# A change to a kernel

A Trainium2 kernel in raw Bass. Each change is traced through the code before it is run; then its result is given, and at the end why.

## The inputs

From the reference program:

~~~python
kernel_name = 'mk_early_fusion_d2_tok_img1024_r4_f9e221'
~~~

The reference program's inputs, by name, type and shape:

~~~text
x: float32 [64, 3, 96, 96]
txt: float32 [64, 32, 256]
L0_tok_W: float32 [256, 768]
L0_tok_b: float32 [256]
L0_tok_cls_token: float32 [1, 1, 256]
L0_tok_pos_embed: float32 [1, 37, 256]
L0_attn_Wk: float32 [256, 256]
L0_attn_bk: float32 [256]
L0_attn_Wq: float32 [256, 256]
L0_attn_bq: float32 [256]
L0_attn_Wv: float32 [256, 256]
L0_attn_bv: float32 [256]
L0_attn_Wp: float32 [256, 256]
L0_attn_bp: float32 [256]
L0_ffn_W1: float32 [1024, 256]
L0_ffn_b1: float32 [1024]
L0_ffn_W2: float32 [256, 1024]
L0_ffn_b2: float32 [256]
L1_attn_B_w: float32 [128, 256]
L1_attn_C_w: float32 [256, 128]
L1_attn_log_A: float32 [128]
L1_attn_D_param: float32 [256]
L1_ffn_router_w: float32 [256, 8]
L1_ffn_w0_kernel: float32 [8, 256, 1368]
L1_ffn_w1_kernel: float32 [8, 256, 1368]
L1_ffn_wo_kernel: float32 [8, 1368, 256]
~~~

## The kernel

This version passes the check below. Parts that the changes do not touch are left out, as marked.

~~~python
from contextlib import ExitStack
import concourse.bass as bass
from concourse import mybir
F32 = mybir.dt.float32
F32R = mybir.dt.float32r
BF16 = mybir.dt.bfloat16
U32 = mybir.dt.uint32
ALU = mybir.AluOpType
ACT = mybir.ActivationFunctionType
AX = mybir.AxisListType.X
P = 128
B = 64
NPATCH = 36
NTXT = 32
L = 1 + NPATCH + NTXT
D = 256
KD = D // P
NTOK = B * L
SEQ = 4
T = SEQ * L
NCH = B // SEQ
TT = 92
TPC = T // TT
NTILE = NTOK // TT
G = 8
TPG = NTILE // G
GSEQ = B // G
PD = 768
KP = PD // P
GP = GSEQ * NPATCH
F = 1024
KF = F // P
NS = 128
E = 8
CAP = 140
H = 1368
HT = [(i * P, min(P, H - i * P)) for i in range(-(-H // P))]
NH = len(HT)
SLOTS = G * CAP
# ... lines 40 to 43 left out
NROW = E * SLOTS
ROW = D + 1 + E
BIG = 65536.0
# ... lines 47 to 55 left out
def fixed(c):
    return isinstance(c, int)
def fusion_kernel(nc, patches, txt, cls, pos0, pos, tok_b, w_patch, w_k, w_q, w_vT, w_p, b_k, b_q, b_v, b_p,
# ... lines 59 to 61 left out
    with ctx:
        def sem(name):
            return ctx.enter_context(nc.semaphore(name))
        def sbuf(stack, name, shape, dt=F32):
            return stack.enter_context(nc.sbuf_tensor(name, shape, dt))
        xrows = nc.dram_tensor("xrows", (NROW, ROW), F32).ap()
        idt = sbuf(ctx, "idt", [P, P])
        wst = sbuf(ctx, "wst", [P, 2 * KD, H])
        wost = sbuf(ctx, "wost", [P, NH, D])
        pre = ExitStack()
        h = sbuf(pre, "h", [TT, NTILE, D])
        xt = sbuf(pre, "xt", [TT, TPC, D])
        xhi = [sbuf(pre, f"xhi{u}", [P, KD, T], F32R) for u in range(2)]
        xlo = [sbuf(pre, f"xlo{u}", [P, KD, T], F32R) for u in range(2)]
        oT = sbuf(pre, "oT", [P, KD, T])
        st = sbuf(pre, "st", [TT, TPC, 6])
        mv = sbuf(pre, "mv", [TT, TPC, 2])
        ve = sbuf(pre, "ve", [TT, TPC])
# ... lines 80 to 88 stand in the diff
        clo = sbuf(pre, "clo", [P, D], F32R)
        dmat = sbuf(pre, "dmat", [P, KD, P])
        dhi = sbuf(pre, "dhi", [P, KD, P], F32R)
        dlo = sbuf(pre, "dlo", [P, KD, P], F32R)
        at = sbuf(pre, "at", [P, L])
# ... lines 94 to 105 left out
        wr = sbuf(pre, "wr", [P, KD, E])
        base = sbuf(pre, "base", [TT, G, 2 * E])
        rev = sbuf(pre, "rev", [TT, E])
        upf = sbuf(pre, "upf", [TT, TT])
        up = sbuf(pre, "up", [TT, TT], BF16)
# ... lines 111 to 116 stand in the diff
        qlo = sbuf(layers, "qlo", [P, KD, D], F32R)
        vhi = sbuf(layers, "vhi", [P, KD, D], F32R)
        vlo = sbuf(layers, "vlo", [P, KD, D], F32R)
        bvx = sbuf(layers, "bvx", [P, KD, L])
        bvp = sbuf(layers, "bvp", [L, D])
# ... lines 122 to 143 left out
        wm = sbuf(layers, "wm", [L, T])
        wa = sbuf(layers, "wa", [L, T])
        we = sbuf(layers, "we", [L, T])
        wl = sbuf(layers, "wl", [L, T])
        wp = [sbuf(layers, f"wp{u}", [L, T]) for u in range(2)]
# ... lines 149 to 171 stand in the diff
        wlo = sbuf(ctx, "wlo", [P, 2 * KD, H], F32R)
        wohi = sbuf(ctx, "wohi", [P, NH, D], F32R)
        wolo = sbuf(ctx, "wolo", [P, NH, D], F32R)
# ... lines 175 to 184 left out
        def psum(name):
            return ctx.enter_context(nc.psum_tensor(name, [P, 1024], F32))
        X, O, S, R = psum("X"), psum("O"), psum("S"), psum("R")
        def banks(t, n, m=P):
            return t[0:m, :].rearrange("p (k n) -> p k n", k=2)[:, :, 0:n]
        def tok3(t):
            return t[0:TT, 0:TPC * D].rearrange("p (t n) -> p t n", t=TPC)
        quarter = [S[:, 0:512], S[:, 512:1024], R[:, 0:512], R[:, 512:1024]]
        names = """first_loaded loaded patch0 patch1 txt0 txt1 set_hi set_gam set_dve set_act set_pe set_pool zero_ready quant passed
        wp_hi wp_lo ehi_done elo_done e_ps e_emb e_txt e_tr e_h
        bn_done mv_done ve_done rstd_done xn_done xT_done hi_done lo_done
# ... lines 196 to 202 stand in the diff
        patch_loaded, txt_loaded, row_loaded = [s["patch0"], s["patch1"]], [s["txt0"], s["txt1"]], [s["row0"], s["row1"], s["row2"]]
        block = ctx.enter_context(nc.Block())
        def stand_alone(e):
            e.sem_inc(s["passed"], 1)
        def chunks(e, body, n):
            body(0, 0, True, False)
            body(1, 1, False, False)
            with e.Fori(1, n // 2 - 1) as i:
                body(i * 2, 0, False, False)
# ... lines 212 to 217 stand in the diff
        wflat = wst[:].rearrange("p a n -> p (a n)")
        oflat = wost[:].rearrange("p a n -> p (a n)")
        def wst_view(n, at_, k):
            return wst[:].rearrange("p a n -> p (a n)")[:, at_:at_ + n].rearrange("p (k n) -> p k n", k=k)
        wp_st = wst_view(KP * D, 0, KP)
        k_st, q_st, v_st, p_st = (wst_view(KD * D, KP * D + i * KD * D, KD) for i in range(4))
        c_st = wflat[:, 3584:3584 + D]
        b_st = wst_view(KD * NS, 3840, KD)
# ... lines 226 to 233 stand in the diff
            one = bass.ds(e, 1)
            for i, w in enumerate((w0, w1)):
                sp.dma_start(wst[:, i * KD:(i + 1) * KD, :],
                             w[one].rearrange("e (k p) h -> (e p) k h", p=P)).then_inc(s["w_load"], 16)
            full = NH - 1
            sp.dma_start(wost[:, 0:full, :],
                         wo[one, 0:full * P, :].rearrange("e (t p) n -> (e p) t n", p=P)).then_inc(s["wo_load"], 16)
            sp.dma_start(wost[0:HT[-1][1], full, :],
                         wo[one, full * P:H, :].rearrange("e p n -> (e p) n")).then_inc(s["wo_load"], 16)
# ... lines 243 to 251 left out
        def _(sp):
# ... lines 253 to 263 left out
            ):
                sp.dma_start(dst, src).then_inc(s["loaded"], 16)
            sp.dma_start(rev[:], revno).then_inc(s["loaded"], 16)
            sp.dma_start(upf[:], upper).then_inc(s["loaded"], 16)
            sp.dma_start(tno[:], tokno).then_inc(s["loaded"], 16)
            with sp.Fori(1, G // 2) as i:
                for u in range(2):
                    one = bass.ds(i * 2 + u, 1)
                    sp.wait_ge(s["elo_done"], i * 2 + (u - 1))
                    sp.dma_start(pst[u][:], patches[one].rearrange("a p b n -> (a p) b n")).then_inc(patch_loaded[u], 16)
                    sp.wait_ge(s["e_txt"], i * 2 + (u - 1))
                    sp.dma_start(tst[u], txt[one].rearrange("a p k b n -> (a p) k b n")).then_inc(txt_loaded[u], 16)
            sp.wait_ge(s["zero_ready"], 2)
            sp.dma_start(xrows.rearrange("(p a) n -> p a n", p=P),
                         zrow.unsqueeze(1).to_broadcast([P, NROW // P, ROW])).then_inc(s["xz_done"], 16)
# ... lines 279 to 288 stand in the diff
                sp.wait_ge(s["w_lo"], e * NH + NH)
                sp.wait_ge(s["wo_lo"], e * NH + NH)
                load_expert(sp, e + 1)
                for j in range(NJ):
# ... lines 293 to 299 stand in the diff
                i = nc.vector.bn_stats(st[:, t, :], tiles(h, c)[:, t, :])
            i.then_inc(s["bn_done"], 1)
            dve.wait_ge(s["bn_done"], n + 1)
            stand_alone(dve)
            for t in range(TPC):
                i = nc.vector.bn_aggr(mv[:, t, :], st[:, t, :])
            i.then_inc(s["mv_done"], 1)
        def ln_rstd(pool, n):
            pool.wait_ge(s["mv_done"], n + 1)
            nc.gpsimd.tensor_tensor(ve[:], mv[:, :, 1], epst[:], ALU.add).then_inc(s["ve_done"], 1)
            pool.wait_ge(s["ve_done"], n + 1)
            nc.gpsimd.tensor_tensor(rstd[:], ve[:], mhalf[:], ALU.pow).then_inc(s["rstd_done"], 1)
        def ln_norm(dve, n, c):
            dve.wait_ge(s["rstd_done"], n + 1)
# ... lines 314 to 319 left out
        def ln_transpose(pe, n):
            pe.wait_ge(s["xn_done"], n + 1)
            for t in range(TPC):
                for k in range(KD):
                    i = nc.tensor.transpose(banks(X, T)[:, k, t * TT:(t + 1) * TT], xt[:, t, k * P:(k + 1) * P],
                                            idt[0:TT, 0:TT])
            i.then_inc(s["xT_done"], 1)
# ... lines 327 to 331 left out
            nc.vector.tensor_tensor(xlo[u][:], banks(X, T), xhi[u][:].bitcast(F32), ALU.subtract).then_inc(s["lo_done"], 1)
        def add_back(dve, r, c):
            dve.wait_ge(s["res_tr"], r + 1)
            nc.vector.tensor_tensor(tiles(h, c), tiles(h, c), tok3(X), ALU.add).then_inc(s["res_added"], 1)
        def back_transpose(pe, r, n):
            pe.wait_ge(s["res_sb"], r + 1)
            pe.wait_ge(s["lo_done"], n + 1)
            for t in range(TPC):
                for k in range(KD):
                    i = nc.tensor.transpose(tok3(X)[:, t, k * P:(k + 1) * P], oT[:, k, t * TT:(t + 1) * TT], idt[:])
            i.then_inc(s["res_tr"], 1)
        def mm3(o, ahi, alo, xh, xl, start, stop):
            nc.tensor.matmul(o, ahi, xh, start=start, stop=False)
            nc.tensor.matmul(o, ahi, xl, start=False, stop=False)
            return nc.tensor.matmul(o, alo, xh, start=False, stop=stop)
        @block.tensor
        def _(pe):
# ... lines 349 to 400 left out
            def attention(c, u, first, last):
# ... lines 402 to 429 left out
                for b in range(SEQ):
                    bs = slice(b * L, (b + 1) * L)
# ... lines 432 to 448 left out
            def ffn(c, u, first, last):
# ... lines 450 to 469 left out
                if last:
                    for f in range(KF):
                        down(c, f)
                        if f == 0:
                            pe.wait_ge(s["res_added"], NCH + c - 1)
                            back_transpose(pe, NCH + c - 1, n + 1)
                    pe.wait_ge(s["res_added"], NCH + c)
                    back_transpose(pe, NCH + c, n + 1)
            chunks(pe, ffn, NCH)
            def ssm_out(c, u):
                pe.wait_ge(s["s_lo"], c + 1)
                pe.wait_ge(s["res_sb"], 2 * NCH + c)
                for m in range(KD):
                    ms = slice(m * P, (m + 1) * P)
                    o = banks(O, T)[:, m, :]
# ... lines 485 to 550 stand in the diff
                    pe.wait_ge(s["gx_lo"], e * NJ + j)
                n = CHUNKS[j][1]
                for t, (a0, a) in enumerate(slot_tiles(n)):
                    for k in range(KD):
# ... lines 555 to 561 stand in the diff
                for j, (_, n) in enumerate(CHUNKS):
                    q = e * NJ + j
                    pe.wait_ge(s["gx_lo"], q + 1)
                    for i, (h0, hn) in enumerate(HT):
# ... lines 566 to 568 left out
                        for w in range(2):
                            for k in range(KD):
                                ins = mm3(banks((S, R)[i % 2], n, hn)[:, w, :], whi[:, w * KD + k, h0:h0 + hn],
                                          wlo[:, w * KD + k, h0:h0 + hn], gxhi[j][:, k, 0:n], gxlo[j][:, k, 0:n],
                                          k == 0, k == KD - 1)
                        ins.then_inc(s["up_ps"], 1)
# ... lines 575 to 578 left out
                    for t, (a0, a) in enumerate(slot_tiles(n)):
                        pe.wait_ge(s["y_sb"], q * ST + (ST, ST - 1, ST + 1)[t])
                        o = O[0:a, (t % 2) * 512:(t % 2) * 512 + D]
                        for i, (h0, hn) in enumerate(HT):
# ... lines 583 to 589 left out
                            ins = nc.tensor.matmul(o, ll, wohi[0:hn, i, :], start=False, stop=i == NH - 1)
# ... lines 591 to 595 left out
        def _(act):
# ... lines 597 to 626 left out
            def result(r, src_done, count, bias):
                act.wait_ge(src_done, count)
                if not (fixed(r) and r == 0):
                    act.wait_ge(s["res_tr"], r)
                if bias is None:
                    i = nc.scalar.activation(oT[:], banks(O, T), ACT.Copy)
                else:
                    for m in range(KD):
                        i = nc.scalar.activation(oT[:, m, :], banks(O, T)[:, m, :], ACT.Identity, bias=bias[:, m:m + 1])
                i.then_inc(s["res_sb"], 1)
# ... lines 637 to 659 left out
            def ffn(c, u, first, last):
# ... lines 661 to 663 left out
                for f in range(KF):
                    act.wait_ge(s["f_ps"], c * KF + f + 1)
                    if f >= 4 or not first:
                        act.wait_ge(s["f_split"], c * KF + f - 3)
                    nc.scalar.activation(rf[f % 4][:], quarter[f % 4][:, 0:T], ACT.Relu, bias=b1t[:, f:f + 1])
                    if not first:
                        act.wait_ge(s["f_down"], (c - 1) * KF + f + 1)
                    nc.scalar.activation(hhi[:, f, :], quarter[f % 4][:, 0:T], ACT.Relu,
                                         bias=b1t[:, f:f + 1]).then_inc(s["f_relu"], 1)
                    if f == 1:
                        ln_hi(act, n + 1, 1 - u)
                if last:
# ... lines 676 to 721 stand in the diff
                split_w(0, i)
            act.wait_ge(s["gx_ps"], 1)
            nc.scalar.activation(gxhi[0][:, :, 0:CHUNKS[0][1]], banks(X, CHUNKS[0][1]), ACT.Copy).then_inc(s["gx_hi"], 1)
            def expert(e, last):
                for j, (_, n) in enumerate(CHUNKS):
                    q = e * NJ + j
                    def hidden_hi(i):
                        hn = HT[i][1]
                        act.wait_ge(s["hm_done"], q * NH + i + 1 + NH)
                        nc.scalar.activation(mhi[0:hn, i, 0:n], hm[i % 2][0:hn, 0:n], ACT.Copy).then_inc(s["mhi_done"], 1)
# ... lines 732 to 749 left out
                    if not (last and j == NJ - 1):
                        nn = CHUNKS[(j + 1) % NJ][1]
                        act.wait_ge(s["gx_ps"], q + 2)
                        nc.scalar.activation(gxhi[(j + 1) % NJ][:, :, 0:nn], banks(X, nn), ACT.Copy).then_inc(s["gx_hi"], 1)
                    for t, (a0, a) in enumerate(slot_tiles(n)):
# ... lines 755 to 757 left out
                        nc.scalar.activation(ys[t][0:a, :], O[0:a, (t % 2) * 512:(t % 2) * 512 + D], ACT.Copy,
                                             scale=gate[j][0:a, t:t + 1]).then_inc(s["y_sb"], 1)
            with act.Fori(0, E - 1) as e:
                expert(e, False)
            expert(E - 1, True)
        @block.vector
# ... lines 764 to 769 stand in the diff
            nc.vector.tensor_tensor(clst[:], clst[:], pos0t[:], ALU.add).then_inc(s["quant"], 1)
            nc.vector.tensor_tensor(posb[:], posb[:], tokbt[:].unsqueeze(2).to_broadcast([P, KD, NPATCH]),
                                    ALU.add).then_inc(s["quant"], 1)
# ... lines 773 to 777 left out
            nc.vector.tensor_tensor(wplo[:], wp_st, wphi[:].bitcast(F32), ALU.subtract).then_inc(s["wp_lo"], 1)
            def embed(g, u, first, last):
                def place_patches(g, u):
# ... lines 781 to 783 left out
                    for k in range(KD):
                        src = (S, R)[u][:, k * 512:k * 512 + GP].rearrange("p (b n) -> p b n", b=GSEQ)
# ... lines 786 to 806 left out
            for i, (w, wq) in enumerate(((w1st[:], w1q), (w2_st, w2q))):
# ... lines 808 to 811 left out
                ins = nc.vector.tensor_scalar(wq[:], w, -1.0, None, ALU.max)
# ... lines 813 to 815 left out
            for lo, src, hi in ((klo, k_st, khi), (qlo, q_st, qhi), (blo, b_st, bhi), (dlo, dmat[:], dhi),
                                (clo, c_st, chi), (vlo, banks(S, D), vhi)):
                ins = nc.vector.tensor_tensor(lo[:], src, hi[:].bitcast(F32), ALU.subtract)
# ... lines 819 to 866 left out
            def ffn(c, u, first, last):
                n = c + NCH
                def split(f):
                    dve.wait_ge(s["f_relu"], c * KF + f + 1)
                    nc.vector.tensor_tensor(hlo[:, f, :], rf[f % 4][:], hhi[:, f, :].bitcast(F32),
                                            ALU.subtract).then_inc(s["f_split"], 1)
# ... lines 873 to 881 left out
                if not (fixed(c) and c < 2):
                    add_back(dve, NCH + c - 2, c - 2)
                split(6)
                split(7)
                if last:
# ... lines 887 to 978 stand in the diff
                a, last = slot_tiles(CHUNKS[j][1])[0][1], slot_tiles(CHUNKS[j][1])[2][1]
                for n, ts in ((a, slice(0, 2)), (last, slice(2, 3))):
                    nc.vector.tensor_copy(tix[j][0:n, ts], gr[j][0:n, ts, D])
                    i = nc.vector.tensor_copy(gate[j][0:n, ts].unsqueeze(2), gr[j][0:n, ts, bass.ds(e + D + 1, 1)])
                i.then_inc(s["meta"], 1)
            def gx_split(j, q):
                n = CHUNKS[j][1]
                dve.wait_ge(s["gx_hi"], q + 1)
                nc.vector.tensor_tensor(gxlo[j][:, :, 0:n], banks(X, n), gxhi[j][:, :, 0:n].bitcast(F32),
                                        ALU.subtract).then_inc(s["gx_lo"], 1)
# ... lines 989 to 1025 left out
            with dve.Fori(0, E - 1) as e:
                expert(e, False)
            expert(E - 1, True)
        @block.gpsimd
        def _(pool):
# ... lines 1031 to 1037 stand in the diff
                    pool.wait_ge(s["e_tr"], g * 2 - 2)
                stand_alone(pool)
                for k in range(KD):
                    i = nc.gpsimd.tensor_copy(emb[u][:, k, :, 1 + NPATCH:], tst[u][:, k])
# ... lines 1042 to 1058 stand in the diff
                        r = (e * NJ + j) * ST + t
                        pool.wait_ge(s["y_sb"], r + 1 + ST)
                        stand_alone(pool)
                        pool.indirect_dma_start(out=out, out_offset=bass.IndirectOffsetOnAxis(tix[j][0:a, t:t + 1], 0),
                                                in_=ys[t][0:a, :], in_offset=None, bounds_check=NTOK - 1,
                                                oob_is_err=False, compute_op=ALU.add).then_inc(s["added"], 16)
# ... lines 1065 to 1115 left out
~~~

## The check

Each version is built for the chip and then run in the instruction-level simulator with its race detector on. The run must end, and the outputs must be finite and agree with the reference within bounds. A version can fail by a data race, a semaphore race, a deadlock, NaN or inf, wrong values, a read of memory that it has not written, or a refusal by the build. The simulator fills memory that was never written with NaN and refuses most reads of bytes that still belong to an earlier tile.

## Change 1, to the kernel above

~~~diff
--- before.py
+++ after.py
@@ -80,9 +80,7 @@
         rstd = sbuf(pre, "rstd", [TT, TPC])
         mhalf = sbuf(pre, "mhalf", [TT, TPC])
         epst = sbuf(pre, "epst", [TT, TPC])
-        w1st = sbuf(pre, "w1st", [P, KD, F])
-        w1q = sbuf(pre, "w1q", [P, KD, F], F32R)
-        w2q = sbuf(pre, "w2q", [P, KF, D], F32R)
+        mone = sbuf(pre, "mone", [TT, TPC])
         bhi = sbuf(pre, "bhi", [P, KD, NS], F32R)
         blo = sbuf(pre, "blo", [P, KD, NS], F32R)
         chi = sbuf(pre, "chi", [P, D], F32R)
@@ -111,6 +109,9 @@
         ones = sbuf(pre, "ones", [TT, TT], BF16)
         tno = sbuf(pre, "tno", [TT, NTILE])
         layers = ExitStack()
+        w1st = sbuf(layers, "w1st", [P, KD, F])
+        w1q = sbuf(layers, "w1q", [P, KD, F], F32R)
+        w2q = sbuf(layers, "w2q", [P, KF, D], F32R)
         khi = sbuf(layers, "khi", [P, KD, D], F32R)
         klo = sbuf(layers, "klo", [P, KD, D], F32R)
         qhi = sbuf(layers, "qhi", [P, KD, D], F32R)
@@ -149,23 +150,29 @@
         hhi = sbuf(layers, "hhi", [P, KF, T], F32R)
         hlo = sbuf(layers, "hlo", [P, KF, T], F32R)
         rf = [sbuf(layers, f"rf{i}", [P, T]) for i in range(4)]
-        hs = [sbuf(layers, f"hs{u}", [P, T]) for u in range(2)]
-        shi = [sbuf(layers, f"shi{u}", [P, T], F32R) for u in range(2)]
-        slo = [sbuf(layers, f"slo{u}", [P, T], F32R) for u in range(2)]
         layers.close()
+        hs = [sbuf(pre, f"hs{u}", [P, T]) for u in range(2)]
+        shi = [sbuf(pre, f"shi{u}", [P, T], F32R) for u in range(2)]
+        slo = [sbuf(pre, f"slo{u}", [P, T], F32R) for u in range(2)]
         rows = sbuf(pre, "rows", [TT, NTILE, ROW])
+        rxt = sbuf(pre, "rxt", [TT, TPC, D])
+        rst = sbuf(pre, "rst", [TT, TPC, 6])
+        rmv = sbuf(pre, "rmv", [TT, TPC, 2])
+        rve = sbuf(pre, "rve", [TT, TPC])
+        rrstd = sbuf(pre, "rrstd", [TT, TPC])
+        rmn = sbuf(pre, "rmn", [TT, TPC])
+        rnb = sbuf(pre, "rnb", [TT, TPC])
         xf = [sbuf(pre, f"xf{u}", [P, KD, T]) for u in range(2)]
-        lgT = [sbuf(pre, f"lgT{u}", [E, T]) for u in range(2)]
-        lg = sbuf(pre, "lg", [TT, NTILE, E])
-        r8 = [sbuf(pre, f"r8{i}", [TT, NTILE, E]) for i in range(3)]
-        m16 = sbuf(pre, "m16", [TT, NTILE, 2 * E], BF16)
-        p16 = sbuf(pre, "p16", [TT, NTILE, 2 * E])
-        k16 = sbuf(pre, "k16", [TT, NTILE, 2 * E])
-        q16 = sbuf(pre, "q16", [TT, NTILE, 2 * E])
-        cnt = sbuf(pre, "cnt", [TT, G, E])
-        r1 = [sbuf(pre, f"r1{i}", [TT, NTILE]) for i in range(3)]
-        top = sbuf(pre, "top", [TT, NTILE, 2])
-        t2 = [sbuf(pre, f"t2{i}", [TT, NTILE, 2]) for i in range(4)]
+        lg = sbuf(pre, "lg", [TT, TPG, E])
+        r8 = [sbuf(pre, f"r8{i}", [TT, TPG, E]) for i in range(3)]
+        m16 = sbuf(pre, "m16", [TT, TPG, 2 * E], BF16)
+        p16 = sbuf(pre, "p16", [TT, TPG, 2 * E])
+        k16 = sbuf(pre, "k16", [TT, TPG, 2 * E])
+        q16 = sbuf(pre, "q16", [TT, TPG, 2 * E])
+        cnt = sbuf(pre, "cnt", [TT, 1, E])
+        r1 = [sbuf(pre, f"r1{i}", [TT, TPG]) for i in range(3)]
+        top = sbuf(pre, "top", [TT, TPG, 2])
+        t2 = [sbuf(pre, f"t2{i}", [TT, TPG, 2]) for i in range(4)]
         slot = sbuf(pre, "slot", [TT, NTILE, 2], U32)
         pre.close()
         whi = sbuf(ctx, "whi", [P, 2 * KD, H], F32R)
@@ -196,7 +203,8 @@
         k_ps q_ps v_ps zk_done zq_done rot_k rot_q kR_done qR_done v_done w_ps wm_done wa_done we_done wl_done
         wp_done ao_ps f_ps f_relu f_split f_down s_ps s_scan s_hi s_lo so_ps
         res_sb res_tr res_added
-        h_out rx_done lgt_ps lgt_sb lg_ps lg_sb rt rt_act rt_pe scattered xz_done
+        h_out rbn_done rmv_done rve_done rrs_done rmn_done rnb_done rxn_done rows_done rxT_done rx_done
+        lg_ps lg_taken tno_done rt rt_act rt_pe scattered xz_done
         w_load wo_load w_hi w_lo wo_hi wo_lo row0 row1 row2 gx_ps gx_hi gx_lo meta
         up_ps gl_done hm_done mhi_done mlo_done y_ps y_sb added settled""".split()
         s = {n: sem(n) for n in names}
@@ -212,6 +220,19 @@
                 body(i * 2 + 1, 1, False, False)
             body(n - 2, 0, False, False)
             body(n - 1, 1, False, True)
+        ROUTE, SCATTER, END = 6, 8, NCH + 6
+        def pipeline(e, body, first, end):
+            for c in range(first):
+                body(c, c % 2, c // 2)
+            with e.Fori(first // 2, NCH // 2 - 1) as i:
+                body(i * 2, 0, i)
+                body(i * 2 + 1, 1, i)
+            for c in range(NCH - 2, end):
+                body(c, c % 2, c // 2)
+        def live(c, lag):
+            return not fixed(c) or 0 <= c - lag < NCH
+        def live_group(i, lag):
+            return not fixed(i) or 0 <= i - lag < G
         def tiles(a, c, n=TPC):
             return a[:, c * n:(c + 1) * n, :] if fixed(c) else a[:, bass.ds(c * n, n), :]
         N_FIRST, N_LOADED = 6, 24
@@ -226,8 +247,11 @@
         w2_st = oflat[:, 0:KF * D].rearrange("p (k n) -> p k n", k=KF)
         zrow = wflat[:, 4096:4096 + ROW]
         tst = [wflat[:, 4400 + u * 512:4912 + u * 512].rearrange("p (k b n) -> p k b n", k=KD, b=GSEQ) for u in range(2)]
-        before = [t[0:TT, 0:NTILE * E].rearrange("p (t e) -> p t e", e=2 * E) for t in (O, S)]
-        RT_CHOICES, RT_ALL = 16, 32
+        state_ps = S[:, 0:T]
+        logit_ps = S[0:TT, 512:512 + TPC * E].rearrange("p (t e) -> p t e", t=TPC)
+        before = S[0:TT, 640:640 + TPG * 2 * E].rearrange("p (t e) -> p t e", e=2 * E)
+        counts = S[0:TT, 768:768 + E]
+        RT_CHOICES, RT_TAKEN, RT_ALL = 16, 18, 30
         def pair8(a):
             return a[:].rearrange("p t (c e) -> p t c e", c=2)
         def load_expert(sp, e):
@@ -279,10 +303,12 @@
             sp.wait_ge(s["xz_done"], 16)
             sp.wait_ge(s["set_dve"], 3)
             load_expert(sp, 0)
-            sp.wait_ge(s["res_added"], 3 * NCH)
-            sp.dma_start(out.rearrange("(t p) n -> p t n", p=TT), h[:]).then_inc(s["h_out"], 16)
+            with sp.Fori(0, NCH) as c:
+                sp.wait_ge(s["res_added"], c + (2 * NCH + 1))
+                sp.dma_start(out.rearrange("(t p) n -> p t n", p=TT)[:, bass.ds(c * TPC, TPC), :],
+                             tiles(h, c)).then_inc(s["h_out"], 16)
             sp.wait_ge(s["scattered"], 16 * 2 * NTILE)
-            sp.wait_ge(s["h_out"], 16)
+            sp.wait_ge(s["h_out"], 16 * NCH)
             for j in range(NJ):
                 load_rows(sp, 0, j)
             with sp.Fori(0, E - 1) as e:
@@ -293,7 +319,7 @@
                     sp.wait_ge(s["gx_ps"], e * NJ + j + 1)
                     sp.wait_ge(s["meta"], e * NJ + j + 1)
                     load_rows(sp, e + 1, j)
-            sp.wait_ge(s["h_out"], 16)
+            sp.wait_ge(s["h_out"], 16 * NCH)
             sp.wait_ge(s["added"], 16 * ST * NJ * E)
         def ln_stats(dve, n, c):
             for t in range(TPC):
@@ -485,66 +511,64 @@
                     mm3(o, chi[:, ms], clo[:, ms], shi[u][:], slo[u][:], True, False)
                     i = mm3(o, dhi[:, m, :], dlo[:, m, :], xhi[u][:, m, :], xlo[u][:, m, :], False, True)
                 i.then_inc(s["so_ps"], 1)
-            def ssm(c, u, first, last):
-                n = c + 2 * NCH
-                early = fixed(c) and c < 2
-                pe.wait_ge(s["lo_done"], n + 1)
-                if not early:
-                    pe.wait_ge(s["s_scan"], c - 1)
-                for k in range(KD):
-                    i = mm3(quarter[u][:, 0:T], bhi[:, k, :], blo[:, k, :], xhi[u][:, k, :], xlo[u][:, k, :],
-                            k == 0, k == KD - 1)
-                i.then_inc(s["s_ps"], 1)
-                if not first:
-                    ssm_out(c - 1, 1 - u)
-                if not last:
-                    pe.wait_ge(s["res_added"], 2 * NCH if early else 2 * NCH + c - 2)
-                    ln_transpose(pe, n + 1)
-                if not early:
-                    back_transpose(pe, 2 * NCH + c - 2, n if last else n + 1)
-                if last:
-                    ssm_out(c, u)
-                    for k in (c - 1, c):
-                        pe.wait_ge(s["res_added"], 2 * NCH + k)
-                        back_transpose(pe, 2 * NCH + k, n)
-            chunks(pe, ssm, NCH)
-            pe.wait_ge(s["res_added"], 3 * NCH)
+            def router_transpose(c):
+                pe.wait_ge(s["rxn_done"], c + 1)
+                if not (fixed(c) and c == 0):
+                    pe.wait_ge(s["rx_done"], c)
+                for t in range(TPC):
+                    for k in range(KD):
+                        i = nc.tensor.transpose(banks(R, T)[:, k, t * TT:(t + 1) * TT], rxt[:, t, k * P:(k + 1) * P],
+                                                idt[0:TT, 0:TT])
+                i.then_inc(s["rxT_done"], 1)
             def logits(c, u):
                 pe.wait_ge(s["rx_done"], c + 1)
-                for k in range(KD):
-                    i = nc.tensor.matmul(quarter[u][0:E, 0:T], wr[:, k, :], xf[u][:, k, :],
-                                         start=k == 0, stop=k == KD - 1)
-                i.then_inc(s["lgt_ps"], 1)
-                pe.wait_ge(s["lgt_sb"], c + 1)
-                if not (fixed(c) and c < 2):
-                    pe.wait_ge(s["lg_sb"], c - 1)
-                stand_alone(pe)
+                if not (fixed(c) and c == 0):
+                    pe.wait_ge(s["lg_taken"], c)
                 for t in range(TPC):
-                    o = R[0:TT, u * 512 + t * E:u * 512 + (t + 1) * E]
-                    i = nc.tensor.transpose(o, lgT[u][:, t * TT:(t + 1) * TT], idt[0:E, 0:E])
+                    for k in range(KD):
+                        i = nc.tensor.matmul(logit_ps[:, t, :], xf[u][:, k, t * TT:(t + 1) * TT], wr[:, k, :],
+                                             start=k == 0, stop=k == KD - 1)
                 i.then_inc(s["lg_ps"], 1)
-            def router(c, u, first, last):
-                if not first:
-                    pe.wait_ge(s["rx_done"], c)
-                ln_transpose(pe, c + 3 * NCH)
-                if not first:
-                    logits(c - 1, 1 - u)
-                if last:
-                    logits(c, u)
-            chunks(pe, router, NCH)
-            pe.wait_ge(s["rt"], RT_CHOICES)
-            for g in range(G):
-                mg = m16[:, g * TPG:(g + 1) * TPG, :]
-                gb = before[g // 4][:, (g % 4) * TPG:(g % 4 + 1) * TPG, :]
-                nc.tensor.matmul(gb, up[:], mg, start=True, stop=False)
+            def count_tokens(g):
+                pe.wait_ge(s["rt"], g * RT_ALL + RT_CHOICES)
+                nc.tensor.matmul(before, up[:], m16[:], start=True, stop=False)
                 for t in range(TPG - 1):
                     n = TPG - 1 - t
-                    nc.tensor.matmul(gb[:, t + 1:, :], ones[:], mg[:, t:t + 1, :].to_broadcast([TT, n, 2 * E]),
+                    nc.tensor.matmul(before[:, t + 1:, :], ones[:], m16[:, t:t + 1, :].to_broadcast([TT, n, 2 * E]),
                                      start=False, stop=t == TPG - 2)
                 for t in range(TPG):
-                    i = nc.tensor.matmul(X[0:TT, g * E:(g + 1) * E], ones[:], mg[:, t, 0:E],
-                                         start=t == 0, stop=t == TPG - 1)
-            i.then_inc(s["rt_pe"], 1)
+                    i = nc.tensor.matmul(counts, ones[:], m16[:, t, 0:E], start=t == 0, stop=t == TPG - 1)
+                i.then_inc(s["rt_pe"], 1)
+            def ssm(c, u, half):
+                n = c + 2 * NCH
+                if live(c, 0):
+                    pe.wait_ge(s["lo_done"], n + 1)
+                    if not (fixed(c) and c == 0):
+                        pe.wait_ge(s["s_scan"], c)
+                    for k in range(KD):
+                        i = mm3(state_ps, bhi[:, k, :], blo[:, k, :], xhi[u][:, k, :], xlo[u][:, k, :],
+                                k == 0, k == KD - 1)
+                    i.then_inc(s["s_ps"], 1)
+                if live(c, 1):
+                    ssm_out(c - 1, 1 - u)
+                if u == 1 and live_group(half, ROUTE // 2):
+                    if live(c, 5):
+                        pe.wait_ge(s["lg_taken"], c - 4)
+                    count_tokens(half - ROUTE // 2)
+                if live(c, -1):
+                    pe.wait_ge(s["res_added"], 2 * NCH if fixed(c) and c < 2 else 2 * NCH + c - 2)
+                    ln_transpose(pe, n + 1)
+                if live(c, 2):
+                    if not live(c, -1):
+                        pe.wait_ge(s["res_added"], 2 * NCH + c - 2)
+                    back_transpose(pe, 2 * NCH + c - 2, n + 1 if live(c, -1) else 3 * NCH - 1)
+                if live(c, 3):
+                    router_transpose(c - 3)
+                if live(c, 4):
+                    if u == 1 and live_group(half, ROUTE // 2):
+                        pe.wait_ge(s["rt"], (half - ROUTE // 2) * RT_ALL + RT_TAKEN)
+                    logits(c - 4, u)
+            pipeline(pe, ssm, ROUTE, END)
             def gx_transpose(e, j, first):
                 pe.wait_ge(row_loaded[j], e * 32 + 32)
                 if not first:
@@ -555,7 +579,7 @@
                         i = nc.tensor.transpose(banks(X, n)[:, k, a0:a0 + a], gr[j][0:a, t, k * P:(k + 1) * P],
                                                 idt[0:a, 0:a])
                 i.then_inc(s["gx_ps"], 1)
-            pe.wait_ge(s["rt"], RT_ALL)
+            pe.wait_ge(s["rt"], G * RT_ALL)
             pe.sem_inc(s["y_ps"], 1)
             gx_transpose(0, 0, True)
             def expert(e, last):
@@ -676,46 +700,42 @@
                     result(NCH + c - 1, s["f_down"], c * KF, b2t)
                     result(NCH + c, s["f_down"], (c + 1) * KF, b2t)
             chunks(act, ffn, NCH)
-            def ssm(c, u, first, last):
+            def ssm(c, u, half):
                 n = c + 2 * NCH
-                early = fixed(c) and c < 2
-                act.wait_ge(s["s_scan"], c + 1)
-                if not early:
-                    act.wait_ge(s["so_ps"], c - 1)
-                nc.scalar.activation(shi[u][:], hs[u][:], ACT.Copy).then_inc(s["s_hi"], 1)
-                if not last:
+                if live(c, 0):
+                    act.wait_ge(s["s_scan"], c + 1)
+                    if not (fixed(c) and c < 2):
+                        act.wait_ge(s["so_ps"], c - 1)
+                    nc.scalar.activation(shi[u][:], hs[u][:], ACT.Copy).then_inc(s["s_hi"], 1)
+                if live(c, -1):
                     ln_hi(act, n + 1, 1 - u)
-                if not first:
+                if live(c, 4):
+                    act.wait_ge(s["rxT_done"], c - 3)
+                    if not (fixed(c) and c < 6):
+                        act.wait_ge(s["lg_ps"], c - 5)
+                    nc.scalar.activation(xf[u][:], banks(R, T), ACT.Copy).then_inc(s["rx_done"], 1)
+                if live(c, 1):
                     result(2 * NCH + c - 1, s["so_ps"], c, None)
-                if last:
-                    result(2 * NCH + c, s["so_ps"], c + 1, None)
-            chunks(act, ssm, NCH)
-            def router(c, u, first, last):
-                def logits_out(c, u):
-                    act.wait_ge(s["lgt_ps"], c + 1)
-                    if not (fixed(c) and c < 2):
-                        act.wait_ge(s["lg_ps"], c - 1)
-                    nc.scalar.activation(lgT[u][:], quarter[u][0:E, 0:T], ACT.Copy).then_inc(s["lgt_sb"], 1)
-                    act.wait_ge(s["lg_ps"], c + 1)
-                    nc.scalar.activation(tiles(lg, c), R[0:TT, u * 512:u * 512 + TPC * E].rearrange(
-                        "p (t e) -> p t e", t=TPC), ACT.Copy).then_inc(s["lg_sb"], 1)
-                act.wait_ge(s["xT_done"], c + 3 * NCH + 1)
-                if not (fixed(c) and c < 2):
-                    act.wait_ge(s["lgt_ps"], c - 1)
-                nc.scalar.activation(xf[u][:], banks(X, T), ACT.Copy).then_inc(s["rx_done"], 1)
-                if not first:
-                    logits_out(c - 1, 1 - u)
-                if last:
-                    logits_out(c, u)
-            chunks(act, router, NCH)
-            act.wait_ge(s["rt"], 2)
-            nc.scalar.activation(r8[1][:], r8[0][:], ACT.Exp).then_inc(s["rt_act"], 1)
+                if u == 0 and live_group(half, ROUTE // 2):
+                    g = half - ROUTE // 2
+                    act.wait_ge(s["rt"], g * RT_ALL + 2)
+                    nc.scalar.activation(r8[1][:], r8[0][:], ACT.Exp).then_inc(s["rt_act"], 1)
+                if live(c, 3):
+                    act.wait_ge(s["rnb_done"], c - 2)
+                    if not (fixed(c) and c == 3):
+                        act.wait_ge(s["rxT_done"], c - 3)
+                    for dst, done in ((rxt[:], s["rxn_done"]), (tiles(rows, c - 3)[:, :, 0:D], s["rows_done"])):
+                        for t in range(TPC):
+                            i = nc.scalar.activation(dst[:, t, :], tiles(h, c - 3)[:, t, :], ACT.Identity,
+                                                     scale=rrstd[:, t:t + 1], bias=rnb[:, t:t + 1])
+                        i.then_inc(done, 1)
+            pipeline(act, ssm, ROUTE, END)
             def split_w(e, i, a=0):
                 h0, hn = HT[i]
                 nc.scalar.activation(whi[:, :, h0:h0 + hn], wst[:, :, h0:h0 + hn], ACT.Copy).then_inc(s["w_hi"], 1)
             act.wait_ge(s["scattered"], 16 * 2 * NTILE)
-            act.wait_ge(s["h_out"], 16)
-            act.wait_ge(s["rt"], RT_ALL)
+            act.wait_ge(s["h_out"], 16 * NCH)
+            act.wait_ge(s["rt"], G * RT_ALL)
             act.sem_inc(s["y_sb"], ST)
             act.wait_ge(s["w_load"], 32)
             for i in range(NH):
@@ -764,6 +784,7 @@
         def _(dve):
             nc.vector.memset(mhalf[:], -0.5).then_inc(s["set_pool"], 1)
             nc.vector.memset(epst[:], EPS).then_inc(s["set_pool"], 1)
+            nc.vector.memset(mone[:], -1.0).then_inc(s["set_pool"], 1)
             nc.vector.memset(onesf[:], 1.0).then_inc(s["set_pool"], 1)
             nc.vector.memset(ones[:], 1.0).then_inc(s["set_pool"], 1)
             dve.wait_ge(s["first_loaded"], 16 * N_FIRST)
@@ -887,92 +908,103 @@
                     add_back(dve, NCH + c - 1, c - 1)
                     add_back(dve, NCH + c, c)
             chunks(dve, ffn, NCH)
-            def ssm(c, u, first, last):
+            V = nc.vector
+            full = [TT, TPG, E]
+            def step(g, k, ins, after=None):
+                ins.then_inc(s["rt"], 1)
+                dve.wait_ge(s["rt"], g * RT_ALL + (k if after is None else after))
+                return k + 1
+            def less_max(g):
+                k = step(g, 1, V.tensor_reduce(r1[0][:], lg[:], AX, ALU.max))
+                step(g, k, V.tensor_tensor(r8[0][:], lg[:], r1[0][:].unsqueeze(2).to_broadcast(full), ALU.subtract))
+            def choose(g):
+                dve.wait_ge(s["rt_act"], g + 1)
+                k = step(g, 3, V.tensor_reduce(r1[1][:], r8[1][:], AX, ALU.add))
+                k = step(g, k, V.reciprocal(r1[2][:], r1[1][:]))
+                k = step(g, k, V.tensor_tensor(r8[0][:], r8[1][:], r1[2][:].unsqueeze(2).to_broadcast(full), ALU.mult))
+                for choice in range(2):
+                    src = r8[0] if choice == 0 else r8[2]
+                    best, m = top[:, :, choice:choice + 1], m16[:, :, choice * E:(choice + 1) * E]
+                    k = step(g, k, V.tensor_reduce(top[:, :, choice], src[:], AX, ALU.max))
+                    k = step(g, k, V.tensor_tensor(r8[1][:], src[:], best.to_broadcast(full), ALU.is_equal))
+                    k = step(g, k, V.tensor_tensor(r8[1][:], r8[1][:], rev[:].unsqueeze(1).to_broadcast(full), ALU.mult))
+                    k = step(g, k, V.tensor_reduce(r1[0][:], r8[1][:], AX, ALU.max))
+                    k = step(g, k, V.tensor_tensor(m, r8[1][:], r1[0][:].unsqueeze(2).to_broadcast(full), ALU.is_equal))
+                    if choice == 0:
+                        k = step(g, k, V.scalar_tensor_tensor(r8[2][:], m, 0.0, r8[0][:], ALU.is_equal, ALU.mult))
+                assert k == RT_CHOICES + 1
+            def take_counts(g):
+                dve.wait_ge(s["rt_pe"], g + 1)
+                k = step(g, RT_CHOICES + 1, V.tensor_scalar(cnt[:, 0, :], counts, float(CAP), None, ALU.min))
+                step(g, k, V.tensor_copy(p16[:], before))
+            def place(g):
+                one = slice(g, g + 1) if fixed(g) else bass.ds(g, 1)
+                k = RT_TAKEN + 1
+                second = p16[:, :, E:]
+                k = step(g, k, V.tensor_tensor(second, second, cnt[:].to_broadcast(full), ALU.add))
+                k = step(g, k, V.scalar_tensor_tensor(k16[:], p16[:], float(CAP), m16[:], ALU.is_lt, ALU.mult), k - 1)
+                k = step(g, k, V.tensor_tensor(q16[:], p16[:], base[:, one, :].to_broadcast([TT, TPG, 2 * E]), ALU.add), k - 1)
+                k = step(g, k, V.tensor_reduce(t2[0][:], pair8(k16), AX, ALU.add), k - 1)
+                k = step(g, k, V.tensor_tensor(q16[:], q16[:], k16[:], ALU.mult), k - 1)
+                k = step(g, k, V.tensor_tensor(t2[2][:], t2[0][:], top[:], ALU.mult), k - 1)
+                k = step(g, k, V.tensor_reduce(t2[1][:], pair8(q16), AX, ALU.add), k - 1)
+                k = step(g, k, V.tensor_scalar(t2[3][:], t2[2][:], 0.0, None, ALU.not_equal), k - 1)
+                k = step(g, k, V.tensor_tensor(pair8(q16), pair8(k16), t2[2][:].unsqueeze(3).to_broadcast([TT, TPG, 2, E]),
+                                               ALU.mult), k - 1)
+                k = step(g, k, V.scalar_tensor_tensor(t2[1][:], t2[1][:], BIG, t2[3][:], ALU.subtract, ALU.mult), k - 1)
+                k = step(g, k, V.tensor_tensor(tiles(rows, g, TPG)[:, :, D + 1:], q16[:, :, 0:E], q16[:, :, E:], ALU.add), k - 1)
+                k = step(g, k, V.tensor_scalar(tiles(slot, g, TPG), t2[1][:], BIG, None, ALU.add))
+                assert k == RT_ALL + 1
+            nc.vector.tensor_copy(rows[:, :, D], tno[:]).then_inc(s["tno_done"], 1)
+            def ssm(c, u, half):
                 n = c + 2 * NCH
-                early = fixed(c) and c < 2
-                dve.wait_ge(s["s_ps"], c + 1)
-                if not early:
-                    dve.wait_ge(s["s_lo"], c - 1)
-                for b in range(SEQ):
-                    bs = slice(b * L, (b + 1) * L)
-                    i = nc.vector.tensor_tensor_scan(hs[u][:, bs], at[:], quarter[u][:, bs], 0.0, ALU.mult, ALU.add)
-                i.then_inc(s["s_scan"], 1)
-                if not last:
+                if live(c, 0):
+                    dve.wait_ge(s["s_ps"], c + 1)
+                    if not (fixed(c) and c < 2):
+                        dve.wait_ge(s["s_lo"], c - 1)
+                    for b in range(SEQ):
+                        bs = slice(b * L, (b + 1) * L)
+                        i = nc.vector.tensor_tensor_scan(hs[u][:, bs], at[:], state_ps[:, bs], 0.0, ALU.mult, ALU.add)
+                    i.then_inc(s["s_scan"], 1)
+                if live(c, 5):
+                    dve.wait_ge(s["lg_ps"], c - 4)
+                    nc.vector.tensor_copy(lg[:, (1 - u) * TPC:(2 - u) * TPC, :], logit_ps).then_inc(s["lg_taken"], 1)
+                if live(c, -1):
                     ln_lo(dve, n + 1, 1 - u)
-                if not early:
+                if live(c, 2):
                     add_back(dve, 2 * NCH + c - 2, c - 2)
-                dve.wait_ge(s["s_hi"], c + 1)
-                nc.vector.tensor_tensor(slo[u][:], hs[u][:], shi[u][:].bitcast(F32), ALU.subtract).then_inc(s["s_lo"], 1)
-                if not fixed(c) or c + 2 < NCH:
+                if u == 0 and live_group(half, ROUTE // 2):
+                    dve.wait_ge(s["lg_taken"], c - 4)
+                    less_max(half - ROUTE // 2)
+                if live(c, 0):
+                    dve.wait_ge(s["s_hi"], c + 1)
+                    nc.vector.tensor_tensor(slo[u][:], hs[u][:], shi[u][:].bitcast(F32), ALU.subtract).then_inc(s["s_lo"], 1)
+                if u == 1 and live_group(half, ROUTE // 2):
+                    take_counts(half - ROUTE // 2)
+                if live(c, -2):
                     ln_stats(dve, n + 2, c + 2)
+                if live(c, 2):
+                    dve.wait_ge(s["res_added"], 2 * NCH + c - 1)
+                    if not (fixed(c) and c == 2):
+                        dve.wait_ge(s["rnb_done"], c - 2)
+                    stand_alone(dve)
+                    for t in range(TPC):
+                        i = nc.vector.bn_stats(rst[:, t, :], tiles(h, c - 2)[:, t, :])
+                    i.then_inc(s["rbn_done"], 1)
+                    dve.wait_ge(s["rbn_done"], c - 1)
+                    stand_alone(dve)
+                    for t in range(TPC):
+                        i = nc.vector.bn_aggr(rmv[:, t, :], rst[:, t, :])
+                    i.then_inc(s["rmv_done"], 1)
+                if live_group(half, ROUTE // 2):
+                    (choose, place)[u](half - ROUTE // 2)
+                if live(c, -2):
                     ln_norm(dve, n + 2, c + 2)
-                if last:
-                    add_back(dve, 2 * NCH + c - 1, c - 1)
-                    add_back(dve, 2 * NCH + c, c)
-            chunks(dve, ssm, NCH)
-            dve.wait_ge(s["res_added"], 3 * NCH)
-            def router(c, u, first, last):
-                n = c + 3 * NCH
-                ln_stats(dve, n - 0, c)
-                dve.wait_ge(s["rstd_done"], n + 1)
-                dve.wait_ge(s["xT_done"], n)
-                for t in range(TPC):
-                    i = nc.vector.tensor_scalar(xt[:, t, :], tiles(h, c)[:, t, :], mv[:, t, 0:1], rstd[:, t:t + 1],
-                                                ALU.subtract, ALU.mult)
-                i.then_inc(s["xn_done"], 1)
-                for t in range(TPC):
-                    i = nc.vector.tensor_scalar(tiles(rows, c)[:, t, 0:D], tiles(h, c)[:, t, :], mv[:, t, 0:1],
-                                                rstd[:, t:t + 1], ALU.subtract, ALU.mult)
-            chunks(dve, router, NCH)
-            count = [0]
-            def step(ins):
-                count[0] += 1
-                ins.then_inc(s["rt"], 1)
-                dve.wait_ge(s["rt"], count[0])
-            V = nc.vector
-            full = [TT, NTILE, E]
-            dve.wait_ge(s["lg_sb"], NCH)
-            step(V.tensor_reduce(r1[0][:], lg[:], AX, ALU.max))
-            step(V.tensor_tensor(r8[0][:], lg[:], r1[0][:].unsqueeze(2).to_broadcast(full), ALU.subtract))
-            dve.wait_ge(s["rt_act"], 1)
-            step(V.tensor_reduce(r1[1][:], r8[1][:], AX, ALU.add))
-            step(V.reciprocal(r1[2][:], r1[1][:]))
-            step(V.tensor_tensor(r8[0][:], r8[1][:], r1[2][:].unsqueeze(2).to_broadcast(full), ALU.mult))
-            for choice in range(2):
-                src = r8[0] if choice == 0 else r8[2]
-                es = slice(choice * E, (choice + 1) * E)
-                step(V.tensor_reduce(top[:, :, choice], src[:], AX, ALU.max))
-                step(V.tensor_tensor(r8[1][:], src[:], top[:, :, choice:choice + 1].to_broadcast(full), ALU.is_equal))
-                step(V.tensor_tensor(r8[1][:], r8[1][:], rev[:].unsqueeze(1).to_broadcast(full), ALU.mult))
-                step(V.tensor_reduce(r1[0][:], r8[1][:], AX, ALU.max))
-                step(V.tensor_tensor(m16[:, :, es], r8[1][:], r1[0][:].unsqueeze(2).to_broadcast(full), ALU.is_equal))
-                if choice == 0:
-                    step(V.scalar_tensor_tensor(r8[2][:], m16[:, :, es], 0.0, r8[0][:], ALU.is_equal, ALU.mult))
-            assert count[0] == RT_CHOICES
-            dve.wait_ge(s["rt_pe"], 1)
-            step(V.tensor_scalar(cnt[:], X[0:TT, 0:G * E].rearrange("p (g e) -> p g e", g=G), float(CAP), None, ALU.min))
-            for i in range(2):
-                step(V.tensor_copy(p16[:, i * NTILE // 2:(i + 1) * NTILE // 2, :], before[i]))
-            second = p16[:, :, E:].rearrange("p (g t) e -> p g t e", g=G)
-            step(V.tensor_tensor(second, second, cnt[:].unsqueeze(2).to_broadcast([TT, G, TPG, E]), ALU.add))
-            step(V.scalar_tensor_tensor(k16[:], p16[:], float(CAP), m16[:], ALU.is_lt, ALU.mult))
-            step(V.tensor_reduce(t2[0][:], pair8(k16), AX, ALU.add))
-            step(V.tensor_tensor(q16[:].rearrange("p (g t) e -> p g t e", g=G), p16[:].rearrange("p (g t) e -> p g t e", g=G),
-                                 base[:].unsqueeze(2).to_broadcast([TT, G, TPG, 2 * E]), ALU.add))
-            step(V.tensor_tensor(q16[:], q16[:], k16[:], ALU.mult))
-            step(V.tensor_reduce(t2[1][:], pair8(q16), AX, ALU.add))
-            step(V.tensor_tensor(t2[2][:], t2[0][:], top[:], ALU.mult))
-            step(V.tensor_scalar(t2[3][:], t2[2][:], 0.0, None, ALU.not_equal))
-            step(V.scalar_tensor_tensor(t2[1][:], t2[1][:], BIG, t2[3][:], ALU.subtract, ALU.mult))
-            step(V.tensor_scalar(slot[:], t2[1][:], BIG, None, ALU.add))
-            step(V.tensor_tensor(pair8(q16), pair8(k16), t2[2][:].unsqueeze(3).to_broadcast([TT, NTILE, 2, E]), ALU.mult))
-            step(V.tensor_tensor(rows[:, :, D + 1:], q16[:, :, 0:E], q16[:, :, E:], ALU.add))
-            step(V.tensor_copy(rows[:, :, D], tno[:]))
-            assert count[0] == RT_ALL
+            pipeline(dve, ssm, ROUTE + 2, END)
             dve.sem_inc(s["hm_done"], NH)
             dve.sem_inc(s["mlo_done"], 1)
             dve.wait_ge(s["scattered"], 16 * 2 * NTILE)
-            dve.wait_ge(s["h_out"], 16)
+            dve.wait_ge(s["h_out"], 16 * NCH)
             def take_meta(e, j):
                 dve.wait_ge(row_loaded[j], e * 32 + 32)
                 dve.wait_ge(s["settled"], (e * NJ + j + 1) * ST)
@@ -1031,7 +1063,7 @@
             nc.gpsimd.memset(zrow, 0.0).then_inc(s["zero_ready"], 1)
             pool.wait_ge(s["zero_ready"], 1)
             nc.gpsimd.memset(zrow[:, D:D + 1], BIG).then_inc(s["zero_ready"], 1)
-            pool.wait_ge(s["set_pool"], 4)
+            pool.wait_ge(s["set_pool"], 5)
             def embed(g, u, first, last):
                 pool.wait_ge(txt_loaded[u], (g - u) * 8 + 16 if not fixed(g) else 16 * (g // 2 + 1))
                 if not (fixed(g) and g < 2):
@@ -1042,17 +1074,39 @@
                 i.then_inc(s["e_txt"], 1)
             chunks(pool, embed, G)
             ln_rstd(pool, 0)
-            with pool.Fori(1, 4 * NCH) as n:
+            with pool.Fori(1, 2 * NCH + 2) as n:
                 ln_rstd(pool, n)
-            pool.wait_ge(s["rt"], RT_ALL)
             pool.wait_ge(s["xz_done"], 16)
-            for t in range(NTILE):
-                for choice in range(2):
-                    pool.indirect_dma_start(out=xrows, out_offset=bass.IndirectOffsetOnAxis(slot[:, t, choice:choice + 1], 0),
-                                            in_=rows[:, t, :], in_offset=None, bounds_check=NROW - 1,
-                                            oob_is_err=False).then_inc(s["scattered"], 16)
+            pool.wait_ge(s["tno_done"], 1)
+            def ssm(c, u, half):
+                if live_group(half, SCATTER // 2):
+                    g = half - SCATTER // 2
+                    pool.wait_ge(s["rt"], (g + 1) * RT_ALL)
+                    pool.wait_ge(s["rows_done"], g * 2 + 2)
+                    for t in range(TPC):
+                        for choice in range(2):
+                            k = g * TPG + (u * TPC + t)
+                            pool.indirect_dma_start(out=xrows, out_offset=bass.IndirectOffsetOnAxis(slot[:, k, choice:choice + 1], 0),
+                                                    in_=rows[:, k, :], in_offset=None, bounds_check=NROW - 1,
+                                                    oob_is_err=False).then_inc(s["scattered"], 16)
+                if live(c, -2):
+                    ln_rstd(pool, c + (2 * NCH + 2))
+                if live(c, 2):
+                    m = c - 2
+                    pool.wait_ge(s["rmv_done"], m + 1)
+                    if not (fixed(m) and m == 0):
+                        pool.wait_ge(s["rows_done"], m)
+                    nc.gpsimd.tensor_tensor(rve[:], rmv[:, :, 1], epst[:], ALU.add).then_inc(s["rve_done"], 1)
+                    nc.gpsimd.tensor_tensor(rmn[:], rmv[:, :, 0], mone[:], ALU.mult).then_inc(s["rmn_done"], 1)
+                    pool.wait_ge(s["rve_done"], m + 1)
+                    nc.gpsimd.tensor_tensor(rrstd[:], rve[:], mhalf[:], ALU.pow).then_inc(s["rrs_done"], 1)
+                    pool.wait_ge(s["rmn_done"], m + 1)
+                    pool.wait_ge(s["rrs_done"], m + 1)
+                    nc.gpsimd.tensor_tensor(rnb[:], rmn[:], rrstd[:], ALU.mult).then_inc(s["rnb_done"], 1)
+            for c in range(END + 2):
+                ssm(c, c % 2, c // 2)
             pool.sem_inc(s["settled"], ST * NJ)
-            pool.wait_ge(s["h_out"], 16)
+            pool.wait_ge(s["h_out"], 16 * NCH)
             def expert(e):
                 for j, (_, n) in enumerate(CHUNKS):
                     for t, (a0, a) in enumerate(slot_tiles(n)):
~~~

### Trace

1. Hunks in order.
 - Setup buffers: `mone` is added. `w1st`, `w1q`, `w2q` move from `pre` to `layers`. `hs`, `shi`, `slo` leave `layers` and are allocated after `layers.close()`.
 - Router buffers: `rxt` through `rnb` are new, and `lg` through `t2` shrink to one group of TPG=6 tiles.
 - Semaphores: eleven names come and three go.
 - `pipeline`, `live` and `live_group` are new. `state_ps` takes S bank 0; `logit_ps`, `before` and `counts` take S bank 1.
 - SP stores `h` in 16 pieces, so `h_out` totals 256.
 - PE, ACT, DVE and Pool get a merged SSM, router and scatter pipeline.

2. Trips. NCH=16 and END=22. PE and ACT unroll c=0..5, loop i=3..6 (c=6..13), then unroll 14..21. DVE unrolls 0..7, loops i=4..6 (8..13), then 14..21. Every c occurs once on each. Inside the loops `live` is always true, and c+2 is at most 15, so that holds. Groups: half-3 covers 0..7 for c=6..21. Pool unrolls c=0..23, half-4 covers 0..7, and 8·2·3·2=96 scatters match `16 * 2 * NTILE`.

3. Space. The layers phase loses 24576 bytes from `pre`, gains them in `layers`, and drops 6624 for hs/shi/slo, so it shrinks. The router phase also loses the 24576, while its tables shrink eightfold. No overflow arises.

4. Does `rows` (50880 bytes over w1q, w2q, khi and others) get written while the FFN still reads there? The first write is `nc.vector.tensor_copy(rows[:, :, D], tno[:])`, after DVE's last `add_back(dve, NCH + c, c)`, which waits `res_tr` ≥ 32. PE issues that back transpose after all its FFN matmuls, and the Trainium skill says matmuls complete in program order. PE in turn waited `res_sb` for ACT's last result. The overlay is free. `hs` and `shi` come later still, behind `s_ps` and `s_scan`.

5. The `rt` arithmetic. `less_max` makes 1,2. `choose` makes 3..5, then six and five steps: 6..16, so the assert of 17 holds. `take_counts` makes 17,18. `place` makes 19..30 in twelve steps, so 31 holds. The sum is 30 per group.

6. `place` waits with `k - 1`, so each step sees only the step before last as finished; the Trainium skill warns that consecutive DVE operations may read stale data.
 - 19 `second` is waited in full; 20 k16 and 21 q16 read p16.
 - 22 reads k16 (20). 23 reads q16 (21) and k16. 24 reads t2[0] (22). 25 reads q16 (23). 26 reads t2[2] (24).
 - 27 overwrites q16 after 25 is waited. 28 reads t2[1] (25) and t2[3] (26). 29 reads q16 (27). 30 reads t2[1] (28).
 From step 20 on, adjacent steps never depend on each other, and the last waits for 30.

7. S bank 1 is shared by logits, prefix counts and totals. At odd c=7 (half 3, g=0), PE's `count_tokens` first waits `lg_taken` ≥ 3, so chunk 2, the latest logits issued, has been read. Then `logits(3)` waits `rt` ≥ 18, so `before` and `counts` have been copied. At even c, `logits(c-4)` waits `lg_taken` ≥ c-4. At c=21 there is no logits call, and chunk 15 was taken at c=20 before `less_max(7)`. No two engines meet in the bank.
 A start flag clears bits, not data, across the bank. Each logit group ends before the next starts, and the `before` group has one start and finishes before `counts` starts. The sums hold.

8. S bank 0 is now single. PE waits `s_scan` ≥ c before writing chunk c, so scan c-1 has finished. R: `router_transpose(c-3)` waits `rx_done` ≥ c-3, so chunk c-4 has been copied. X: `ln_transpose` waits `res_added` ≥ 2·NCH+c-2; once no transpose precedes (c=15..17), that wait stands before `back_transpose`, whose `3 * NCH - 1` asks `lo_done` ≥ 48.

9. Deadlock, at middle step c=9 (u=1, g=1). PE: state, `ssm_out(8)`, then `count_tokens(1)`, which needs `choose(1)` from DVE step 8 and `lg_taken` ≥ 5 from DVE step 9 ahead of `ln_lo`. PE then transposes, DVE does `ln_lo`, and PE's `back_transpose(7)` follows. ACT's `result(8)` needs `res_tr` 40, just met. ACT then normalises chunk 6 with `rnb_done` ≥ 7 from Pool step 8, which frees PE's `router_transpose(6)`. `logits(5)` needs `rx_done` 6 (ACT, earlier) and `rt` 48 (DVE `take_counts`, after `rt_pe`). No cycle.
 At even c=8, Exp needs `less_max(1)`, after `add_back(6)`, which PE feeds before it waits for `rxn_done`. Pool at c=9 scatters group 0, ready from DVE step 7, then runs `ln_rstd(43)`, which DVE's later `ln_norm` wants, before it waits `rows_done` ≥ 7. At the tail, c=21 counts and places group 7, and Pool c=22,23 scatters it.

10. Router statistics. DVE overwrites `rst`/`rmv` only after `rnb_done` ≥ c-2, when Pool has finished chunk c-3. Pool rewrites rve, rmn, rrstd, rnb after `rows_done` ≥ m, and ACT writes `rows` after `rxt`, so both readers are done. Pool's own chain waits `rve_done`, `rmn_done`, `rrs_done`. `rxt` waits `rxT_done` ≥ c-3; `xf[u]` waits `lg_ps` ≥ c-5, chunk c-6.

11. Group reuse. `lg` half 1-u holds chunk c-5, whose parity is 1-u; at c=6, `less_max(0)` waits `lg_taken` 2. Index 0 is rewritten at c=7 after step 2 was waited. `m16` for g+1 follows `rt_pe` ≥ g+1, and `r8[0]` follows `rt_act`.

12. Counts and operands. `set_pool` has five memsets and Pool waits 5. `ln_rstd` runs 0..33, then 34..47 for c=0..13. No Pool operand is in PSUM. The PE logit operands are `[128,92]` and `[128,8]`, both F32. ACT scale and bias are `[92,1]`. x·rstd − mean·rstd differs from the old form only by rounding.

13. Scatter and output. Pool waits `rt` ≥ (g+1)·30, `rows_done` ≥ 2g+2, and `tno_done`, covering all three column ranges of `rows`, and `slot`. SP stores chunk c at `res_added` ≥ 33+c. The weight overlay of `pre` waits `scattered`, `h_out` 256, and `rt` 240 on ACT.

14. Weighing. No fault was found. Left-out lines (`ln_norm`, the waits on `loaded`) keep their earlier roles. The riskiest new access is the shared S bank 1, closed by `pe.wait_ge(s["rt"], (half - ROUTE // 2) * RT_ALL + RT_TAKEN)` with the `lg_taken` waits. Small remaining risks are rounding in routing and builder limits on loop expressions. The forecast is a pass.

Verdict before the run: it passes the check (chance of passing: 83 in 100).

### Result

The version passed the check.

## Why change 1 passed

A near version failed with a data race:

~~~text
PsumBankConflict: PSUM bank conflict (core 0): DVE READ(S) and the earlier PE WRITE(S) both use PSUM bank 4, partitions 0-31, and nothing orders them: the earlier instruction is PE instruction #3075 and engine DVE is only synchronized with PE instructions through #3063.
Prior Instruction I-2142 :  PE Matmult out=[dt.float32@S_set+448:[[1024, 92], [1, 8]]] in=[dt.bfloat16@m16_set+80:[[96, 92], [1, 8]], dt.bfloat16@ones_set:[[92, 92], [1, 92]]] start_tensor_calc=False stop_tensor_calc=True tile_size=(128, 128) tile_position=(0, 0)  update:S[rt_pe]++1
[cut]
~~~

From that version to this one (the hunks that bear on the fault; 10 others are left out):

~~~diff
--- before.py
+++ after.py
@@ -249,8 +248,9 @@
         zrow = wflat[:, 4096:4096 + ROW]
         tst = [wflat[:, 4400 + u * 512:4912 + u * 512].rearrange("p (k b n) -> p k b n", k=KD, b=GSEQ) for u in range(2)]
-        logit_ps = [S[0:TT, u * 512 + 288:u * 512 + 288 + TPC * E].rearrange("p (t e) -> p t e", t=TPC) for u in range(2)]
-        before = S[0:TT, 320:320 + TPG * 2 * E].rearrange("p (t e) -> p t e", e=2 * E)
-        counts = S[0:TT, 448:448 + E]
-        RT_CHOICES, RT_ALL = 16, 30
+        state_ps = S[:, 0:T]
+        logit_ps = S[0:TT, 512:512 + TPC * E].rearrange("p (t e) -> p t e", t=TPC)
+        before = S[0:TT, 640:640 + TPG * 2 * E].rearrange("p (t e) -> p t e", e=2 * E)
+        counts = S[0:TT, 768:768 + E]
+        RT_CHOICES, RT_TAKEN, RT_ALL = 16, 18, 30
         def pair8(a):
             return a[:].rearrange("p t (c e) -> p t c e", c=2)
@@ -544,14 +544,16 @@
                 if live(c, 0):
                     pe.wait_ge(s["lo_done"], n + 1)
-                    if not (fixed(c) and c < 2):
-                        pe.wait_ge(s["s_scan"], c - 1)
+                    if not (fixed(c) and c == 0):
+                        pe.wait_ge(s["s_scan"], c)
                     for k in range(KD):
-                        i = mm3(quarter[u][:, 0:T], bhi[:, k, :], blo[:, k, :], xhi[u][:, k, :], xlo[u][:, k, :],
+                        i = mm3(state_ps, bhi[:, k, :], blo[:, k, :], xhi[u][:, k, :], xlo[u][:, k, :],
                                 k == 0, k == KD - 1)
                     i.then_inc(s["s_ps"], 1)
-                if u == 1 and live_group(half, ROUTE // 2):
-                    count_tokens(half - ROUTE // 2)
                 if live(c, 1):
                     ssm_out(c - 1, 1 - u)
+                if u == 1 and live_group(half, ROUTE // 2):
+                    if live(c, 5):
+                        pe.wait_ge(s["lg_taken"], c - 4)
+                    count_tokens(half - ROUTE // 2)
                 if live(c, -1):
                     pe.wait_ge(s["res_added"], 2 * NCH if fixed(c) and c < 2 else 2 * NCH + c - 2)
@@ -961,9 +965,9 @@
                     for b in range(SEQ):
                         bs = slice(b * L, (b + 1) * L)
-                        i = nc.vector.tensor_tensor_scan(hs[u][:, bs], at[:], quarter[u][:, bs], 0.0, ALU.mult, ALU.add)
+                        i = nc.vector.tensor_tensor_scan(hs[u][:, bs], at[:], state_ps[:, bs], 0.0, ALU.mult, ALU.add)
                     i.then_inc(s["s_scan"], 1)
                 if live(c, 5):
                     dve.wait_ge(s["lg_ps"], c - 4)
-                    nc.vector.tensor_copy(lg[:, (1 - u) * TPC:(2 - u) * TPC, :], logit_ps[1 - u]).then_inc(s["lg_taken"], 1)
+                    nc.vector.tensor_copy(lg[:, (1 - u) * TPC:(2 - u) * TPC, :], logit_ps).then_inc(s["lg_taken"], 1)
                 if live(c, -1):
                     ln_lo(dve, n + 1, 1 - u)
~~~

The weakest place is S bank 1, where PE writes `logit_ps`, `before` and `counts` and DVE reads all three. On an odd trip DVE copies chunk c-5 from `logit_ps` while PE is ready to count. The line that orders them is `pe.wait_ge(s["lg_taken"], c - 4)` before `count_tokens`. At c=7 it asks for 3, so chunk 2 has been read.

The near version lacked that wait. Its `counts` began at S+448 and `logit_ps[0]` at S+288, both in the first bank of S. Its count ran right after the state matmuls and waited only for `RT_CHOICES`. The message names the write: the last count matmul, `update:S[rt_pe]++1`. It does not name the DVE instruction. Likely it is the copy of `logit_ps[1 - u]` on an odd trip, which waits for `lg_ps` only: the odd scan reads the other bank, and the reads of `counts` and `before` wait for `rt_pe`. One count is 1+5+6=12 matmuls, and 3075-3063=12, which fits DVE having synchronised last with the `s_ps` matmul just before it.

The deciding rule is that two engines may not touch one PSUM bank and quadrant unordered, even at disjoint columns. The message names the bank and the partitions; that disjoint columns do not help is in the Trainium skill's PSUM page.

On a chip. No chip run of this version is shown, and a pass in the simulator leaves that open.

The trace in hindsight. The forecast was right. Step 7 decided it: it found the shared bank, ran c=7 with `lg_taken` ≥ 3, and closed the return path with `rt` ≥ 18. Those waits order the kind of pair that the near version left open. The recounts agree: 96 scatters, 30 `rt` steps a group, five `set_pool` memsets, `ln_rstd` 0 to 47, `lo_done` 48.

The run settles for the checker the doubts that step 14 left open, rounding in routing and loop expressions in the builder. Step 14's remark that `ln_norm` and the waits on `loaded` "keep their earlier roles" rests on left-out lines, and so does step 9 in part, where it orders the engines through `ln_lo` and `ln_norm`.

To carry over. When a change packs several PE results into one PSUM bank, check for every PE write there that it waits for each DVE read of any columns of that bank, not only of its own; a wait on the data it consumes need not order it after another result's copy.
